# A change to a kernel

A Trainium2 kernel in Tile. Each change is traced through the code before it is run; then its result is given, and at the end why.

## The inputs

From the reference program:

~~~python
kernel_name = 'mk_adj_preln_d2_adj_512_d2737d'
def setup_inputs(seed: int = 0):
    np.random.seed(seed)
    _w = jnp.asarray
    def _rec_inputs():
        import jax
        import jax.numpy as jnp
        _gk = jax.random.key(seed)
        x = 7.22e-05 + 1 * jax.random.normal(jax.random.fold_in(_gk, 1), (64, 256, 512), jnp.float32)
        _a = jax.random.bernoulli(jax.random.fold_in(_gk, 2), 0.03125, (256, 256))
        _af = _a.astype(jnp.float32)
        adj = _af
        return x, adj
    x, adj = _rec_inputs()
    def _L0_gnn_setup():
        import jax, jax.numpy as jnp
        import numpy as np
        B, N, D = (8, 2048, 512)
        key = jax.random.key(seed)
        k1, k2, k3, k4, k5 = jax.random.split(key, 5)
        neuron_states = jax.random.normal(k1, (B, N, D), dtype=jnp.float32)
        adjacency = jax.random.randint(k2, (N, N), 0, 2).astype(jnp.float32)
        scale = 1.0 / np.sqrt(D)
        Wq = jax.random.normal(k3, (D, D), dtype=jnp.float32) * scale
        Wk = jax.random.normal(k4, (D, D), dtype=jnp.float32) * scale
        Wv = jax.random.normal(k5, (D, D), dtype=jnp.float32) * scale
        return {'neuron_states': neuron_states, 'adjacency': adjacency, 'Wq': Wq, 'Wk': Wk, 'Wv': Wv}
    _L0_gnn_all = _L0_gnn_setup()
    _L0_gnn_in = {k: v for k, v in _L0_gnn_all.items() if k in ('Wq', 'Wk', 'Wv', )}
    del _L0_gnn_all
    def _L1_gnn_setup():
        import jax, jax.numpy as jnp
        import numpy as np
        B, N, D, O = (8, 4096, 512, 512)
        key = jax.random.key(seed)
        k1, k2, k3, k4 = jax.random.split(key, 4)
        x = jax.random.normal(k1, (B, N, D), dtype=jnp.float32)
        adj = jax.random.uniform(k2, (N, N), dtype=jnp.float32)
        weight = jax.random.normal(k3, (D, O), dtype=jnp.float32) * 0.02
        bias = jax.random.normal(k4, (O,), dtype=jnp.float32) * 0.02
        return {'x': x, 'adj': adj, 'weight': weight, 'bias': bias}
    _L1_gnn_all = _L1_gnn_setup()
    _L1_gnn_in = {k: v for k, v in _L1_gnn_all.items() if k in ('weight', 'bias', )}
    del _L1_gnn_all
    return {
        "x": x,
        "adj": adj,
        "L0_gnn_Wq": _L0_gnn_in["Wq"],
        "L0_gnn_Wk": _L0_gnn_in["Wk"],
        "L0_gnn_Wv": _L0_gnn_in["Wv"],
        "L1_gnn_weight": _L1_gnn_in["weight"],
        "L1_gnn_bias": _L1_gnn_in["bias"],
    }
~~~

## The kernel

This version passes the check below. Parts that the changes do not touch are left out, as marked.

~~~python
from contextlib import ExitStack
import concourse.bass as bass
import concourse.tile as tile
from concourse import mybir
from concourse.bass import ts
from concourse.masks import make_identity
from concourse._compat import with_exitstack
F32 = mybir.dt.float32
F32R = mybir.dt.float32r
I32 = mybir.dt.int32
AF = mybir.ActivationFunctionType
ALU = mybir.AluOpType
EngineType = mybir.EngineType
EPS = 1e-5
@with_exitstack
def kernel_body(
    ctx: ExitStack,
    tc: tile.TileContext,
    x: bass.AP,
    adj: bass.AP,
    wq: bass.AP,
    wk: bass.AP,
# ... lines 23 to 26 left out
):
    nc = tc.nc
    P = 128
    B, N, D = x.shape
    DC = D // P
    NC = N // P
    NB = 2
    TC = NB * NC
    T = NB * N
    NP = B // NB
    HD = D // 2
    HT_ = T // 2
    HC = DC // 2
    S = 32
    xs = x.rearrange("(i b) (c p) d -> i p b c d", b=NB, p=P)
    outs = out.rearrange("(i b) (c p) d -> i p b c d", b=NB, p=P)
    const = ctx.enter_context(tc.tile_pool(name="const", bufs=1))
    twice = ctx.enter_context(tc.tile_pool(name="twice", bufs=2))
    work = ctx.enter_context(tc.tile_pool(name="work", bufs=1))
    small = ctx.enter_context(tc.tile_pool(name="small", bufs=3))
    ps_m = ctx.enter_context(tc.tile_pool(name="ps_m", bufs=8, space=bass.MemoryType.PSUM))
    X, H, HL, G, V, R, H2, Y, HL2, Y2, second_h, own_steps = ({} for _ in range(12))
    ring = [const.tile([P, NB, NC, D], F32, name=f"x_ring{n}") for n in range(5)]
    blocks = const.tile([P, TC, DC, P], F32, name="blocks")
    v_room = const.tile([P, D], F32, name="v_room")
    def load(i, queue=nc.sync):
        X[i] = ring[i % len(ring)]
        queue.dma_start(out=X[i], in_=xs[i])
    wq_sb = work.tile([P, DC, D], F32, tag="g", name="wq_sb")
    wk_sb = twice.tile([P, DC, D], F32, tag="v", name="wk_sb")
    wv_sb = work.tile([P, DC, D], F32, tag="h2", name="wv_sb")
    adj_sb = work.tile([P, NC, N], F32, tag="placed", name="adj_sb")
    w_sb = const.tile([P, DC, D], F32, name="w_sb")
    bias_bc = const.tile([P, D], F32, name="bias_bc")
# ... lines 61 to 65 left out
    ones = const.tile([P, 1], F32, name="ones")
    nc.gpsimd.memset(ones, 1.0)
    warm = work.tile([P, P], F32, tag="turned", name="warm")
    nc.gpsimd.memset(warm, 0.0)
    ident = const.tile([P, P], F32, name="ident")
    make_identity(nc, ident)
    def load_wv():
        nc.scalar.dma_start(out=wv_sb, in_=wv.rearrange("(c p) d -> p c d", p=P))
    def load_w_and_bias():
        nc.scalar.dma_start(out=w_sb, in_=weight.rearrange("(c p) d -> p c d", p=P))
        nc.scalar.dma_start(
            out=bias_bc, in_=bass.AP(tensor=bias.tensor, offset=bias.offset, ap=[[0, P], [1, D]])
        )
    def flat(t):
        return t.rearrange("p b c d -> p (b c) d")
    def right_blocks(w):
        return lambda j, k: w[:, j * HC : (j + 1) * HC, k * HD : (k + 1) * HD]
    def right_operands(b, t, engine=nc.vector):
        diff = t[3] if len(t) > 3 else b(0, 1)
        def sub(out, x, y):
            engine.tensor_tensor(out, x, y, ALU.subtract)
        steps = [
            lambda: sub(t[1], b(1, 1), b(0, 1)),
            lambda: sub(diff, b(0, 1), b(0, 0)),
            lambda: sub(t[0], b(1, 1), diff),
            lambda: sub(t[2], b(1, 0), t[0]),
        ]
        return {1: b(0, 0), 2: b(1, 0), 3: b(1, 1), 4: t[2], 5: diff, 6: t[0], 7: t[1]}, steps
    def weight_operands(w, name):
        t = const.tile([P, 3, HC, HD], F32, name=f"{name}_t")
        return right_operands(right_blocks(w), [t[:, n] for n in range(3)])
    def second_right(right, name):
        factors, steps = {}, []
        for n in (2, 3):
            t = const.tile([P, 3, P], F32, name=f"{name}_t{n}")
            factors[n], more = right_operands(
                lambda j, k, f=right[n]: f[:, j, ts(k, P)], [t[:, r] for r in range(3)], nc.gpsimd
            )
            steps += more
        return factors, steps
    def run(steps):
        for step in steps:
            step()
    def left_blocks(at):
        return lambda i, j: at[:, j * HC : (j + 1) * HC, i]
    def left_factors(a, s):
        v = nc.vector
        total = s[3] if len(s) > 3 else a(1, 0)
        steps = [
            lambda: v.tensor_sub(s[0], a(0, 0), a(1, 0)),
            lambda: v.tensor_add(total, a(1, 0), a(1, 1)),
            lambda: v.tensor_sub(s[1], total, a(0, 0)),
            lambda: v.tensor_sub(s[2], a(0, 1), s[1]),
        ]
        return {1: a(0, 0), 2: a(0, 1), 3: s[2], 4: a(1, 1), 5: total, 6: s[1], 7: s[0]}, steps
    def left_operands(pool, at, tag, i):
        s = pool.tile([P, 3, HC, HT_], F32, tag=tag, name=f"{tag}_{i}")
        return left_factors(left_blocks(at), [s[:, n] for n in range(3)])
    def winograd_steps(product, take, early=False):
        bank_a = ps_m.tile([P, 512], F32, tag="pm", name="bank_a")
        bank_c = ps_m.tile([P, 512], F32, tag="pm", name="bank_c")
        bank_b = ps_m.tile([P, 512], F32, tag="pm", name="bank_b")
        order = [
            (bank_a, 1, True, 0, 0, True),
            (bank_c, 5, True, 1, 1, True),
            (bank_a, 6, False, 0, 1, True),
            (bank_c, 3, False, 0, 1, False),
            (bank_a, 7, False, 1, 1, False),
            (bank_b, 2, True, 0, 0, False),
            (bank_a, 4, False, 1, 0, True),
        ]
        if early:
            order.insert(1, order.pop(5))
        def step(bank, n, start, i, k, first):
            product(bank, n, start)
            take(i, k, bank, first)
        return [(lambda args=args: step(*args)) for args in order]
    def two_levels(product, take, matmul, add):
        bank_a = ps_m.tile([P, 512], F32, tag="pm", name="bank_a")
        bank_c = ps_m.tile([P, 512], F32, tag="pm", name="bank_c")
        bank_d = ps_m.tile([P, 512], F32, tag="pm", name="bank_d")
        bank_e = ps_m.tile([P, 512], F32, tag="pm", name="bank_e")
        by_k = bank_d.rearrange("p (k s n) -> p k s n", k=2, s=2)
        at_b, at_c = by_k[:, :, 0], by_k[:, :, 1]
        at_a = bank_e[:, : 2 * P].rearrange("p (k n) -> p k n", k=2)
        def both(at, n, start=False):
            for k in range(2):
                matmul(at[:, k], k + 2, n, start and k == 0)
        def a1():
            product(bank_a, 1, True)
            take(0, 0, bank_a, True)
        def c5():
            product(bank_c, 5, True)
            take(1, 1, bank_c, True)
        def a6():
            product(bank_a, 6, False)
            take(0, 1, bank_a, True)
        def c():
            take(0, 1, bank_c, False)
        def a7():
            product(bank_a, 7, False)
            take(1, 1, bank_a, False)
        def a4():
            product(bank_a, 4, False)
            take(1, 0, bank_a, True)
        def g1():
            both(at_a, 1, True)
            both(at_c, 5, True)
            add(0, 0, at_a)
            add(1, 1, at_c)
        def g2():
            both(at_a, 6)
            both(at_c, 3)
            add(0, 1, at_a)
        def g3():
            both(at_a, 7)
            both(at_b, 2)
            add(1, 1, at_a)
            add(0, None, bank_d)
        def g4():
            both(at_a, 4)
            add(1, 0, at_a)
        return dict(a1=a1, c5=c5, a6=a6, c=c, a7=a7, a4=a4, g1=g1, g2=g2, g3=g3, g4=g4)
    def winograd(product, take, side={}, early=False):
        run_steps(winograd_steps(product, take, early), side)
    def run_steps(steps, side):
        for at, step in enumerate(steps):
            step()
            run(side.get(at, ()))
    def product_tokens_moving(left, right):
        def product(bank, n, start):
            for e in range(HC):
                for d in range(HC):
                    nc.tensor.matmul(
                        bank[:, e * HT_ : (e + 1) * HT_], right[n][:, d, ts(e, P)], left[n][:, d, :],
                        start=(start and e == 0 and d == 0), stop=(d == HC - 1),
                        skip_group_check=True,
                    )
        return product
    def product_weights_moving(left, right):
        def product(bank, n, start):
            for b in range(NB):
                for d in range(HC):
                    nc.tensor.matmul(
                        bank[:, b * HD : (b + 1) * HD], left[n][:, d, ts(b, P)], right[n][:, d, :],
                        start=(start and b == 0 and d == 0), stop=(d == HC - 1),
                        skip_group_check=True,
                    )
        return product
    def product_of_tokens(left, right):
        def product(bank, n, start):
            for b in range(NB):
                for d in range(HC):
                    nc.tensor.matmul(
                        bank[:, ts(b, P)], right[n][:, d, ts(b, P)], left[n][:, d, ts(b, P)],
                        start=(start and b == 0 and d == 0), stop=(d == HC - 1),
                        skip_group_check=True,
                    )
        return product
    def norm(src):
        st = small.tile([P, TC, 6], F32, tag="st", name="st")
        mv = small.tile([P, TC, 2], F32, tag="mv", name="mv")
        rs = small.tile([P, TC], F32, tag="rs", name="rs")
        nb = small.tile([P, TC], F32, tag="nb", name="nb")
        def chunk(c):
            nc.vector.bn_stats(st[:, c, :], src[:, c, :])
            nc.vector.bn_aggr(mv[:, c, :], st[:, c, :])
        def root():
            nc.vector.tensor_scalar(rs, mv[:, :, 1], 0.0, EPS, op0=ALU.max, op1=ALU.add)
            nc.scalar.activation(rs, rs, AF.Sqrt)
        def end():
            nc.vector.reciprocal(rs, rs)
            nc.vector.scalar_tensor_tensor(nb, mv[:, :, 0], -1.0, rs, op0=ALU.mult, op1=ALU.mult)
        def relu(dst, c):
            nc.scalar.activation(
                dst, src[:, c, :], AF.Relu, bias=nb[:, c : c + 1], scale=rs[:, c : c + 1]
            )
        return [(lambda c=c: chunk(c)) for c in range(TC)], root, end, relu
    def norm_by_scalar(src):
        sm = small.tile([P, TC], F32, tag="sm", name="sm")
        sq = small.tile([P, TC], F32, tag="sq", name="sq")
        rs = small.tile([P, TC], F32, tag="rs", name="rs")
        nb = small.tile([P, TC], F32, tag="nb", name="nb")
        scratch = blocks.rearrange("p c d e -> p (c d e)")[:, 3 * D :]
        def total(c):
            nc.scalar.activation(scratch, src[:, c, :], AF.Copy, accum_out=sm[:, c : c + 1])
        def mean():
            nc.vector.tensor_single_scalar(sm, sm, -1.0 / D, op=ALU.mult)
        def square(c):
            nc.scalar.activation(
                scratch, src[:, c, :], AF.Square, bias=sm[:, c : c + 1], accum_out=sq[:, c : c + 1]
            )
        def root():
            nc.vector.tensor_scalar(sq, sq, 0.0, EPS * D, op0=ALU.max, op1=ALU.add)
            nc.scalar.activation(rs, sq, AF.Sqrt, scale=1.0 / D)
        def end():
            nc.vector.reciprocal(rs, rs)
            nc.vector.tensor_tensor(nb, sm, rs, ALU.mult)
        def relu(dst, c):
            nc.scalar.activation(
                dst, src[:, c, :], AF.Relu, bias=nb[:, c : c + 1], scale=rs[:, c : c + 1]
            )
        def each(f):
            return [(lambda c=c: f(c)) for c in range(TC)]
        return each(total), mean, each(square), root, end, relu
    def ln0(i):
        if i == 0:
            H[i] = blocks.rearrange("p c d e -> p c (d e)")
        else:
            H[i] = work.tile([P, TC, D], F32, tag="hy", name=f"h_{i}")
        h = H[i]
        chunks, root, end, relu = norm(flat(X[i]))
        return chunks, root, end, [(lambda c=c: relu(h[:, c, :], c)) for c in range(TC)]
    def relus_of_h(i, relu):
        H[i] = h = work.tile([P, TC, D], F32, tag="hy", name=f"h_{i}")
        return [(lambda c=c: relu(h[:, c, :], c)) for c in range(TC)]
    def new_ht(i):
        hh = twice.tile([P, DC * NC + 3 * HC, HT_], F32, tag="ht", name=f"ht_{i}")
        ht = hh[:, : DC * NC].rearrange("p (d h) n -> p d h n", h=NC)
        pair = hh[:, DC * NC : DC * NC + 2 * HC].rearrange("p (d e) n -> p d e n", e=2)
        HL[i], sums = left_factors(left_blocks(ht), [hh[:, DC * NC + 2 * HC :], pair[:, :, 1], pair[:, :, 0]])
        def second():
            room = work.tile([P, 4, 2, P], F32, tag="hs2", name=f"hs2_{i}")
            two = hh[:, HC * NC : DC * NC + 2 * HC].rearrange("p (w d e) n -> p w d e n", w=2, e=2)
            factors, steps = left_factors(
                lambda b, d: two[:, :, d, 0, ts(b, P)], [room[:, n] for n in range(4)]
            )
            HL2[i] = {k: {n: f[:, k - 2] for n, f in factors.items()} for k in (2, 3)}
            return steps
        second_h[i] = second
        return ht, sums
    def transposes_by_matmul(i):
        h = H.pop(i)
        ht, sums = new_ht(i)
        for d in range(DC):
            pt = ps_m.tile([P, T], F32, tag="pm", name="pt")
            for half in range(NC):
                for b in range(NB):
                    nc.tensor.transpose(
                        pt[:, ts(half * NB + b, P)], h[:, b * NC + half, ts(d, P)], ident
                    )
            nc.scalar.copy(ht[:, d].rearrange("p h t -> p (h t)"), pt)
        return sums
    def place_blocks(i):
        h = H.pop(i)
        hv = h.rearrange("p c (d e) -> p c d e", e=P)
        for j in range(P // S):
            for k in range(P // S):
                nc.sync.dma_start(
                    out=blocks[ts(j, S), :, :, ts(k, S)], in_=hv[ts(k, S), :, :, ts(j, S)]
                )
    def transpose_blocks(i):
        ht, sums = new_ht(i)
        by_half = blocks.rearrange("p (b h) d n -> p b h d n", b=NB)
        def step(d, half):
            nc.vector.transpose(
                ht[:, d, half].rearrange("p (b n) -> p b n", b=NB), by_half[:, :, half, d]
            )
        return [(lambda d=d, k=k: step(d, k)) for d in range(DC) for k in range(NC)], sums
    def g_product(i):
        g = work.tile([P, DC, NC, HT_], F32, tag="g", name=f"g_{i}")
        G[i] = g
        def take(t, k, bank, first):
            dst = g[:, k * HC : (k + 1) * HC, t, :]
            src = bank.rearrange("p (e t) -> p e t", e=HC)
            if first:
                nc.scalar.copy(dst, src)
            else:
                nc.vector.tensor_add(dst, src, dst)
        return product_tokens_moving(HL[i], m_right), take
    def project_g(i, side={}):
        winograd(*g_product(i), side)
    def g_by_two_levels(i):
        product, take = g_product(i)
        g = G[i].rearrange("p (k e) t n -> p k e t n", k=2)
        def matmul(out, k, n, start):
            nc.tensor.matmul(
                out, m_second[k][n], HL2[i][k][n], start=start, stop=True, skip_group_check=True
            )
        def add(b, e, sums):
            if e is None:
                dst, sums = G_all[:, :, 0, ts(b, P)], sums.rearrange("p (c n) -> p c n", c=DC)
            else:
                dst = g[:, :, e, 0, ts(b, P)]
            nc.vector.tensor_add(dst, sums, dst)
        G_all = G[i]
        return two_levels(product, take, matmul, add)
    def spare_blocks():
        room = blocks.rearrange("p c d e -> p (c d e)")
        return [room[:, ts(n, 512)].rearrange("p (a b) -> p a b", a=2) for n in range(3)]
    def g_operands(i, room=None):
        g = G[i]
        if room is None:
            t = work.tile([P, 3, HC, HT_], F32, tag="ys", name=f"gt_{i}")
            room = [t[:, n] for n in range(3)]
        G[i], steps = right_operands(lambda j, k: g[:, j * HC : (j + 1) * HC, k], room)
        return steps
    def v_products(i):
        V[i] = twice.tile([P, NB, NC, D], F32, tag="v", name=f"v_{i}")
        def take(t, k, bank, first):
            dst = V[i][:, :, t, k * HD : (k + 1) * HD]
            src = bank.rearrange("p (b e) -> p b e", b=NB)
            if first:
                nc.scalar.copy(dst, src)
            else:
                nc.vector.tensor_add(dst, src, dst)
        return product_weights_moving(HL[i], wv_right), take
    def project_v(i, side={}):
        winograd(*v_products(i), side)
    def second_weights_moving(left, right, x):
        def matmul(out, k, n, start):
            nc.tensor.matmul(
                out, left[k][n], right[k][n], start=start, stop=True, skip_group_check=True
            )
        def add(b, e, sums):
            if e is None:
                dst = x[:, b, 0, :]
            else:
                dst = x[:, b, 0, :].rearrange("p (k e n) -> p k e n", k=2, e=2)[:, :, e]
            nc.vector.tensor_add(dst, sums, dst)
        return matmul, add
    def v_by_two_levels(i):
        products = v_products(i)
        return two_levels(*products, *second_weights_moving(HL2[i], wv_second, V[i]))
    def scores(i, side={}, by_matmul=False, inside=False, own=False):
        left, right = HL.pop(i), G.pop(i)
        rel = work.tile([P, NB, NC, N], F32, tag="rel", name=f"rel_{i}")
        placed = work.tile([P, NB, NC, NC, P], F32, tag="placed", name=f"placed_{i}")
        turned = work.tile([P, NB, NC, NC, P], F32, tag="turned", name=f"turned_{i}")
        rn = small.tile([P, NB, NC], F32, tag="rn", name="rn")
        R[i] = turned, rel, placed
        def take(t, k, bank, first):
            dst = rel[:, :, k, ts(t, P)]
            src = bank[:, :HT_].rearrange("p (b m) -> p b m", b=NB)
            if first:
                nc.scalar.copy(dst, src)
            else:
                nc.vector.tensor_add(dst, src, dst)
        def mask(k):
            nc.vector.tensor_mul(
                rel[:, :, k], rel[:, :, k], adjt_sb[:, k : k + 1, :].to_broadcast([P, NB, N])
            )
        def square_sum(b, k):
            nc.scalar.activation(
                placed[:, b, k].rearrange("p t n -> p (t n)"), rel[:, b, k], AF.Square,
                accum_out=rn[:, b, k : k + 1],
            )
        def root():
            nc.scalar.activation(rn, rn, AF.Sqrt)
        def inverse():
            nc.vector.reciprocal(rn, rn)
        def scale(b, k):
            nc.scalar.activation(rel[:, b, k], rel[:, b, k], AF.Copy, scale=rn[:, b, k : k + 1])
        rv = rel.rearrange("p b k (t m) -> p (b k t) m", m=P)
        pv = placed.rearrange("p b k t n -> p (b k t) n")
        def place():
            for j in range(P // S):
                for k in range(P // S):
                    if j != k or not own:
                        nc.sync.dma_start(
                            out=pv[ts(j, S), :, ts(k, S)], in_=rv[ts(k, S), :, ts(j, S)]
                        )
        def stay(j):
            nc.scalar.copy(pv[ts(j, S), :, ts(j, S)], rv[ts(j, S), :, ts(j, S)])
        own_steps[i] = [(lambda j=j: stay(j)) for j in range(P // S)]
        def turn(b, k):
            nc.vector.transpose(turned[:, b, :, k], placed[:, b, k])
        def each(f):
            return [(lambda b=b, k=k: f(b, k)) for k in range(NC) for b in range(NB)]
        def turn_at_once():
            for b in range(NB):
                pt = ps_m.tile([P, T], F32, tag="pm", name="pr")
                for t in range(NC):
                    for k in range(NC):
                        nc.tensor.transpose(
                            pt[:, ts(t * NC + k, P)], rel[:, b, k, ts(t, P)], ident
                        )
                nc.scalar.copy(turned[:, b].rearrange("p t k n -> p (t k n)"), pt)
        masks, squares = [lambda: mask(0), lambda: mask(1)], each(square_sum)
        if inside:
            side = by_slot(side, {5: masks[1:], 6: squares[2:]})
            masks, squares = masks[:1], squares[:2]
        winograd(product_of_tokens(left, right), take, side)
        if by_matmul:
            return masks, squares, root, inverse, rn, turn_at_once
# ... lines 451 to 454 left out
    def attend(i, side={}, scale=None):
        rel, v, xt = R.pop(i)[0], flat(V.pop(i)), flat(X[i])
        for b in range(NB):
            for n in range(NC):
                c = b * NC + n
                pm = ps_m.tile([P, 512], F32, tag="pm", name="pu")
                for m in range(NC):
                    nc.tensor.matmul(
                        pm[:, :D], rel[:, b, m, n], v[:, b * NC + m, :],
                        start=(m == 0), stop=(m == NC - 1),
                    )
                if scale is None:
                    nc.vector.tensor_add(xt[:, c, :], pm[:, :D], xt[:, c, :])
                else:
                    nc.vector.scalar_tensor_tensor(
                        xt[:, c, :], pm[:, :D], scale[:, b, n : n + 1], xt[:, c, :],
                        op0=ALU.mult, op1=ALU.add,
                    )
                run(side.get(c, ()))
    def attend_operands(i):
        turned, rel, placed = R.pop(i)
        v, spare = V.pop(i), placed.rearrange("p b k t n -> p (b k t n)")
        t = [
            r.rearrange("p (b n) -> p b n", b=NB) for r in (spare[:, :D], v_room, spare[:, D:])
        ]
        room = rel.rearrange("p b k m -> p (b k m)")
        left, left_steps = left_factors(
            lambda n, m: turned[:, :, m, n],
            [room[:, ts(j, HT_)].rearrange("p (b n) -> p b n", b=NB) for j in range(3)],
        )
        right, right_steps = right_operands(
            lambda m, k: v[:, :, m, ts(k, HD)], t
        )
        R[i] = left, right
        return right_steps, left_steps
    def attend_steps(i):
        xt, (left, right) = X[i], R.pop(i)
        def product(bank, n, start):
            for b in range(NB):
                nc.tensor.matmul(
                    bank[:, ts(b, HD)], left[n][:, b], right[n][:, b],
                    start=(start and b == 0), stop=True, skip_group_check=True,
                )
        def take(t, k, bank, first):
            dst = xt[:, :, t, ts(k, HD)]
            nc.vector.tensor_add(dst, bank.rearrange("p (b e) -> p b e", b=NB), dst)
        return winograd_steps(product, take)
    def attend_and_v(i, mixed, v, side):
        one, five, six, three, seven, two, four = attend_steps(i)
        run_steps([
            lambda: run([one, mixed["g4"]]),
            lambda: run([five, v["g1"]]),
            lambda: run([six, v["a7"]]),
            lambda: run([three, v["g2"]]),
            lambda: run([two, v["a4"]]),
            lambda: run([seven, v["g3"]]),
            lambda: run([four, v["g4"]]),
        ], side)
    def ln1(i, exact):
        xt = flat(X[i])
        chunks, root, end, relu = norm(xt)
        H2[i] = work.tile([P, 2, TC, D], F32R if exact else F32, tag="h2", name=f"h2_{i}")
        dst, whole_h = H2[i], {}
        if not exact:
            H2[i] = dst[:, 0]
        def relu_of(c):
            if exact:
                if not whole_h:
                    room = work.tile([P, 2, D], F32, tag="turned", name="h2c")
                    whole_h.update((n, room[:, n % 2]) for n in range(TC))
            relu(whole_h[c] if exact else dst[:, 0, c, :], c)
        def upper(c):
            if exact:
                nc.scalar.copy(dst[:, 0, c, :], whole_h[c])
        def lower(c):
            if exact:
                nc.vector.tensor_sub(dst[:, 1, c, :], whole_h[c], dst[:, 0, c, :].bitcast(F32))
        def each(f):
            return [(lambda c=c: f(c)) for c in range(TC)]
        return chunks, root, end, each(relu_of), each(upper), each(lower)
    def add_bias(i):
        xt = flat(X[i])
        add = nc.gpsimd.tensor_tensor
        return [
            (lambda c=c: add(xt[:, c, :], xt[:, c, :], bias_bc, ALU.add)) for c in range(TC)
        ]
    def gather_steps(i, exact):
        h2 = H2.pop(i)
        if exact:
            terms = [(h2[:, s], adjt_r[:, m, :], m) for m in range(NC) for s in range(2)]
        else:
            terms = [(h2, adjt_sb[:, m, :], m) for m in range(NC)]
        y = work.tile([P, DC, NC, NB, P], F32, tag="hy", name=f"yt_{i}")
        def step(b, d0):
            pm = ps_m.tile([P, 2, N], F32, tag="pm", name="py")
            for d in range(2):
                for n, (left, right, m) in enumerate(terms):
                    nc.tensor.matmul(
                        pm[:, d, :], left[:, b * NC + m, ts(d0 + d, P)], right,
                        start=(n == 0), stop=(n == len(terms) - 1),
                    )
            nc.scalar.copy(
                y[:, d0 : d0 + 2, :, b, :], pm.rearrange("p d (h n) -> p d h n", h=NC)
            )
        Y[i], sums = left_operands(work, y.rearrange("p d h b n -> p d h (b n)"), "ys", i)
        return [(lambda b=b, d0=d0: step(b, d0)) for d0 in range(0, DC, 2) for b in range(NB)], sums
    def gather(i, exact, side={}):
        steps, sums = gather_steps(i, exact)
        run_steps(steps, side)
        return sums
    def second_of_y(i, pool_tag="h2"):
        room = work.tile([P, 2, 3, P], F32, tag=pool_tag, name=f"ys2_{i}")
        factors, steps = {}, []
        for k in (2, 3):
            factors[k], more = left_factors(
                lambda b, d, f=Y[i][k]: f[:, d, ts(b, P)], [room[:, k - 2, n] for n in range(3)]
            )
            steps.append(more)
        Y2[i] = factors
        return steps[0][:2] + steps[1][:2] + steps[0][2:] + steps[1][2:]
    def mix_by_two_levels(i):
        xt = X.pop(i)
        last = i + 1 == NP
        def take(t, k, bank, first):
            block = (slice(None), slice(None), t, slice(k * HD, (k + 1) * HD))
            nc.vector.tensor_add(xt[block], bank.rearrange("p (b e) -> p b e", b=NB), xt[block])
            if last and (t, k) not in ((0, 0), (0, 1)):
                taken.append((t, k))
                if taken.count((t, k)) == (2 if k else 1):
                    nc.sync.dma_start(out=outs[i][block], in_=xt[block])
        taken = []
        product = product_weights_moving(Y.pop(i), w_right)
        matmul, add = second_weights_moving(Y2.pop(i), w_second, xt)
        steps = two_levels(product, take, matmul, add)
        def third():
            steps_g3()
            if last:
                nc.sync.dma_start(out=outs[i][:, 0, 0, :], in_=xt[:, 0, 0, :])
        def fourth():
            steps_g4()
            if last:
                nc.sync.dma_start(out=outs[i][:, 1, 0, :], in_=xt[:, 1, 0, :])
            else:
                nc.gpsimd.dma_start(out=outs[i], in_=xt)
        steps_g3, steps_g4 = steps["g3"], steps["g4"]
        steps.update(g3=third, g4=fourth)
        return steps
    def by_slot(*works):
        side = {}
        for work_items in works:
            for n, items in work_items.items():
                side[n] = side.get(n, []) + list(items)
        return side
    def layer_1(parts):
        root, end, relus, uppers, lowers = parts
        return {
            0: [root, end, relus[0], relus[1]],
            1: [uppers[0], uppers[1]],
            2: [lowers[0], relus[2], lowers[1], relus[3]],
            3: [uppers[2], uppers[3]],
            4: [lowers[2]],
            5: [lowers[3]],
        }
    def before_pairs():
        root_table = small.tile([P, 1], F32, tag="rt", name="root_table")
        nc.scalar.activation(root_table, ones, AF.Sqrt)
        pz = ps_m.tile([P, 512], F32, tag="pm", name="pz")
        for _ in range(8):
            nc.tensor.matmul(pz[:, :P], warm, warm, start=True, stop=True)
        m_rooms = work.tile([P, 3, HC, HT_], F32, tag="ys", name="m_rooms")
        m_room = work.tile([P, 4, 2, P], F32, tag="hs2", name="m_room")
# ... lines 626 to 630 left out
        wk_t = work.tile([P, 4, HC, HD], F32, tag="hy", name="wk_t")
        m_factors, right_steps = right_operands(right_blocks(wk_sb), [wk_t[:, n] for n in range(4)])
        low = work.tile([P, NC * N], I32, tag="rel", name="low")
        stats, root, end, relus = ln0(0)
        def look():
            nc.vector.tensor_single_scalar(
                low, adj_sb.rearrange("p c n -> p (c n)").bitcast(I32), 0xFFF, op=ALU.bitwise_and
            )
            nc.vector.tensor_reduce(low_max, low, axis=mybir.AxisListType.X, op=ALU.max)
            pf = ps_m.tile([P, 512], F32, tag="pm", name="pf")
            nc.tensor.matmul(pf[0:1, 0:1], low_max, ones, start=True, stop=True)
            nc.vector.tensor_copy(low_any, pf[0:1, 0:1])
        def transpose_adj():
            pt = ps_m.tile([P, 512], F32, tag="pm", name="pta")
            for m in range(NC):
                for n in range(NC):
                    nc.tensor.transpose(
                        pt[:, m * N + n * P : m * N + (n + 1) * P], adj_sb[:, n, ts(m, P)], ident
                    )
            nc.scalar.copy(adjt_sb, pt[:, : NC * N].rearrange("p (m n) -> p m n", m=NC))
        def transpose_wv():
            for d in range(DC):
                pt = ps_m.tile([P, 512], F32, tag="pm", name="ptw")
                for e in range(DC):
                    nc.tensor.transpose(pt[:, ts(e, P)], wv_sb[:, e, ts(d, P)], ident)
                if d < HC:
                    nc.scalar.copy(wvt_sb[:, d, :], pt[:, :D])
                else:
                    nc.vector.tensor_copy(wvt_sb[:, d, :], pt[:, :D])
        def take(t, k, bank, first):
            dst = m_sb[:, t * HC : (t + 1) * HC, k * HD : (k + 1) * HD]
            src = bank.rearrange("p (c e) -> p c e", c=HC)
            if first:
                nc.scalar.copy(dst, src)
            else:
                nc.vector.tensor_add(dst, src, dst)
# ... lines 667 to 678 left out
    adjt_sb = const.tile([P, NC, N], F32, name="adjt_sb")
    adjt_r = const.tile([P, NC, N], F32R, name="adjt_r")
    low_max = const.tile([P, 1], F32, name="low_max")
    low_any = const.tile([1, 1], I32, name="low_any")
    m_sb = const.tile([P, DC, D], F32, name="m_sb")
    wvt_sb = const.tile([P, DC, D], F32, name="wvt_sb")
    m_right, m_steps = weight_operands(m_sb, "m")
    wv_right, wv_steps = weight_operands(wvt_sb, "wv")
    w_right, w_steps = weight_operands(w_sb, "w")
    m_second, m_second_steps = second_right(m_right, "m2")
    wv_second, wv_second_steps = second_right(wv_right, "wv2")
    w_second, w_second_steps = second_right(w_right, "w2")
    in_order = {EngineType.PE, EngineType.DVE, EngineType.Activation}
    with tc.manual_schedule(engines=in_order):
# ... lines 693 to 695 left out
    def pairs(exact):
        with tc.manual_schedule(engines=in_order):
            state = first_pairs(exact)
            for i in range(1, NP - 3):
                state = steady(i, exact, *state)
            last_pairs(exact, *state)
    def g_and_v(i, side):
        g, v = g_by_two_levels(i), v_by_two_levels(i)
        run_steps([
            g["a1"], g["c5"], lambda: run([g["a6"], g["g1"]]), v["a1"],
            lambda: run([g["c"], g["a7"], g["g2"]]), v["c5"], lambda: run([g["a4"], g["g3"]]),
        ], side)
        return g, v
    def mix_and_v(i, g, v, side):
        m = mix_by_two_levels(i)
        run_steps([
            m["a1"], m["c5"], lambda: run([m["a6"], m["c"]]), lambda: run([m["g1"], v["a6"]]),
            lambda: run([m["a7"], m["g2"], g["g4"], v["c"]]), lambda: run([m["a4"], m["g3"]]),
        ], side)
        return m
    def first_pairs(exact):
        sums = transposes_by_matmul(0)
        stats, root, end, relus = ln0(1)
        run(sums)
        project_g(0, {
            0: stats[0:1] + [lambda: load(3, nc.scalar)],
# ... lines 722 to 728 left out
        stats, root, end, relus = ln0(2)
# ... lines 730 to 733 left out
        masks, squares, norm_root, inverse, scales, place, turns = scores(0, {
            0: turned1[2:4], 1: turned1[4:6], 2: turned1[6:8], 3: relus[0:1] + sums1[0:1],
            4: relus[1:2] + sums1[1:2], 5: relus[2:3], 6: relus[3:4],
        })
        place_blocks(2)
        stats, root, end, relus = ln0(3)
# ... lines 740 to 753 left out
        place_blocks(3)
        run(wv_second_steps)
        masks, squares, norm_root, inverse, scales, place, turns = scores(1, {
            0: sums2[1:2], 1: sums2[2:3], 2: sums2[3:4],
        })
        stats, *parts = ln1(0, exact)
        h_second = second_h.pop(2)()
        attend(0, by_slot({c: [stats[c]] for c in range(TC)}, {
            0: masks[0:1], 1: masks[1:2] + squares[0:2], 2: squares[2:4] + [norm_root],
        }))
        turned3, sums3 = transpose_blocks(3)
        if exact:
            nc.vector.tensor_copy(adjt_r, adjt_sb)
        g, v = g_and_v(2, by_slot(layer_1(parts), {
            1: h_second + [inverse], 2: turned3[0:4], 3: scales + [place],
            4: add_bias(0) + turned3[4:6], 5: turned3[6:8], 6: sums3[0:1],
        }))
        v_steps, rel_steps = attend_operands(1)
        y_products, y_steps = gather_steps(0, exact)
        run_steps(y_products, {
            0: sums3[1:3], 1: sums3[3:4], 2: y_steps[0:1], 3: v_steps[0:1],
        })
        y_second = second_of_y(0)
# ... lines 777 to 784 left out
    def steady(i, exact, relu0, v_last, mixed, v):
        gs = g_operands(i + 1)
        relus0 = relus_of_h(i + 3, relu0)
        stats, root, end, relus, uppers, lowers = ln1(i, exact)
        halves = [stats[b * NC + t] for t in range(NC) for b in range(NB)]
        attend_and_v(i, mixed, v, {
            0: relus0[0:2] + v_last, 1: relus0[2:4] + gs[0:1], 2: gs[1:2],
            3: gs[2:3], 4: gs[3:4] + halves[0:1], 5: halves[1:2],
        })
        place_blocks(i + 3)
        if i + 4 < NP:
            load(i + 4)
        HL2.pop(i + 1)
        h_second = second_h.pop(i + 2)()
        masks, squares, norm_root, inverse, scales, place, turns = scores(i + 1, {
            0: halves[2:3], 1: halves[3:4] + h_second[0:1], 2: [root] + h_second[1:4],
            3: [end] + relus[0:1], 4: relus[1:2],
        }, inside=True, own=True)
        turned, sums = transpose_blocks(i + 3)
        v_steps, rel_steps = attend_operands(i + 1)
        g, v = g_and_v(i + 2, {
            0: masks + squares + [norm_root] + turned[0:4] + [inverse] + scales + [place],
            1: uppers[0:2] + lowers[0:2],
            2: relus[2:4],
            3: uppers[2:4] + turned[4:8],
            4: lowers[2:3] + sums[0:1] + add_bias(i),
            5: own_steps[i + 1][0:2] + lowers[3:4] + sums[1:3],
            6: own_steps[i + 1][2:4] + sums[3:4] + v_steps[0:1],
        })
        y_products, y_steps = gather_steps(i, exact)
        run_steps(y_products, {0: v_steps[1:2], 2: y_steps[0:1], 3: turns})
        y_second = second_of_y(i)
        totals, row_squares, mean, root0, end0, relu0 = [], [], [], [], [], None
        if i + 4 < NP:
            totals, *middle, relu0 = norm_by_scalar(flat(X[i + 4]))
# ... lines 820 to 828 left out
    def last_pairs(exact, relu0, v_last, mixed, v):
        a, b, c = NP - 3, NP - 2, NP - 1
        gs = g_operands(b)
        stats, root, end, relus, uppers, lowers = ln1(a, exact)
        halves = [stats[e * NC + t] for t in range(NC) for e in range(NB)]
        attend_and_v(a, mixed, v, {
            0: v_last, 1: gs[0:1], 2: gs[1:2], 3: gs[2:3], 4: gs[3:4] + halves[0:1],
            5: halves[1:2],
        })
        h_second = second_h.pop(c)()
        masks, squares, norm_root, inverse, scales, place, turns = scores(b, {
            0: halves[2:3], 1: halves[3:4] + h_second[0:1], 2: [root] + h_second[1:4],
            3: [end] + relus[0:1], 4: relus[1:2],
        }, inside=True)
        g, v = g_and_v(c, {
            0: masks + squares + [norm_root, inverse] + scales + [place],
            1: uppers[0:2] + lowers[0:2],
            2: relus[2:4],
            3: uppers[2:4],
            4: lowers[2:3] + add_bias(a),
            5: lowers[3:4],
        })
        y_steps = gather(a, exact)
        g["g4"]()
        gs = g_operands(c, spare_blocks())
        run_steps([v["a6"], v["g1"], v["a7"], v["g2"], v["a4"], v["g3"]], {
            0: gs[0:2] + [v["c"]], 1: gs[2:3], 2: gs[3:4], 3: y_steps[0:1], 4: y_steps[1:3],
            5: y_steps[3:4] + turns,
        })
        y_second = second_of_y(a, "hs2")
        masks, squares, norm_root, inverse, rn, turn_at_once = scores(
            c, {0: [v["g4"]], 1: y_second[0:4], 2: y_second[4:8]}, by_matmul=True
        )
# ... lines 862 to 866 left out
        root, end, relus, uppers, lowers = parts
# ... lines 868 to 885 left out
        root, end, relus, uppers, lowers = parts
# ... lines 887 to 894 left out
        run_steps(y_products, {0: [m["g4"]], 2: y_steps[0:1]})
# ... lines 896 to 906 left out
    H[0] = first[1]
    with either.Else():
        pairs(False)
_INS = ["x", "adj", "L0_gnn_Wq", "L0_gnn_Wk", "L0_gnn_Wv", "L1_gnn_weight", "L1_gnn_bias"]
_OUTS = [((64, 256, 512), "float32")]
def kernel(**inputs):
# ... lines 913 to 919 left out
    for name in _INS:
        a = _np.ascontiguousarray(inputs[name])
        arrays[f"in_{name}_dram"] = a
        args.append(nc.dram_tensor(f"in_{name}_dram", a.shape, _mybir.dt.from_np(a.dtype), kind="ExternalInput").ap())
    for i, (shape, dtype) in enumerate(_OUTS):
        dt = _mybir.dt.from_np(_np.dtype(dtype))
        args.append(nc.dram_tensor(f"out_{i}_dram", shape, dt, kind="ExternalOutput").ap())
# ... lines 927 to 932 left out
~~~

## The check

Each version is built for the chip and then run in the instruction-level simulator with its race detector on. The run must end, and the outputs must be finite and agree with the reference within bounds. A version can fail by a data race, a semaphore race, a deadlock, NaN or inf, wrong values, a read of memory that it has not written, or a refusal by the build. The simulator fills memory that was never written with NaN and refuses most reads of bytes that still belong to an earlier tile. Tile gives a tile its slot at its first write; tiles of one tag take their slots in the order in which the code first writes them, while other ready work may be reordered; a deadlock over slots is found when the kernel is built.

## Change 1, to the kernel above

~~~diff
--- before.py
+++ after.py
@@ -45,7 +45,7 @@
     work = ctx.enter_context(tc.tile_pool(name="work", bufs=1))
     small = ctx.enter_context(tc.tile_pool(name="small", bufs=3))
     ps_m = ctx.enter_context(tc.tile_pool(name="ps_m", bufs=8, space=bass.MemoryType.PSUM))
-    X, H, HL, G, V, R, H2, Y, HL2, Y2, second_h, own_steps = ({} for _ in range(12))
+    X, H, HL, G, V, R, H2, Y, HL2, Y2, second_h, own_steps, late = ({} for _ in range(13))
     ring = [const.tile([P, NB, NC, D], F32, name=f"x_ring{n}") for n in range(5)]
     blocks = const.tile([P, TC, DC, P], F32, name="blocks")
     v_room = const.tile([P, D], F32, name="v_room")
@@ -94,12 +94,14 @@
     def weight_operands(w, name):
         t = const.tile([P, 3, HC, HD], F32, name=f"{name}_t")
         return right_operands(right_blocks(w), [t[:, n] for n in range(3)])
-    def second_right(right, name):
+    def second_right(right, name, room=None):
         factors, steps = {}, []
-        for n in (2, 3):
-            t = const.tile([P, 3, P], F32, name=f"{name}_t{n}")
+        for n in (2, 3) if room is None else (2, 3, 4):
+            rooms = 3 if n < 4 else 2
+            t = const.tile([P, rooms, P], F32, name=f"{name}_t{n}")
+            t = [t[:, r] for r in range(rooms)] + [room]
             factors[n], more = right_operands(
-                lambda j, k, f=right[n]: f[:, j, ts(k, P)], [t[:, r] for r in range(3)], nc.gpsimd
+                lambda j, k, f=right[n]: f[:, j, ts(k, P)], t[:3], nc.gpsimd
             )
             steps += more
         return factors, steps
@@ -140,7 +142,7 @@
             product(bank, n, start)
             take(i, k, bank, first)
         return [(lambda args=args: step(*args)) for args in order]
-    def two_levels(product, take, matmul, add):
+    def two_levels(product, take, matmul, add, add_to_four=None):
         bank_a = ps_m.tile([P, 512], F32, tag="pm", name="bank_a")
         bank_c = ps_m.tile([P, 512], F32, tag="pm", name="bank_c")
         bank_d = ps_m.tile([P, 512], F32, tag="pm", name="bank_d")
@@ -185,7 +187,26 @@
         def g4():
             both(at_a, 4)
             add(1, 0, at_a)
-        return dict(a1=a1, c5=c5, a6=a6, c=c, a7=a7, a4=a4, g1=g1, g2=g2, g3=g3, g4=g4)
+        four_a, four_c = bank_e[:, 2 * P : 3 * P], bank_e[:, 3 * P :]
+        def h1():
+            for n, at in ((2, 0), (3, 2), (4, 1)):
+                matmul(bank_a[:, ts(at, P)], 4, n, False)
+            matmul(four_a, 4, 1, False)
+            matmul(four_c, 4, 5, False)
+            take(1, 0, bank_a, True)
+        def h1_sums():
+            add_to_four(0, 0, four_a)
+            add_to_four(None, 1, four_c)
+        def h2():
+            matmul(four_a, 4, 6, False)
+            add_to_four(0, 1, four_a)
+        def h3():
+            matmul(four_a, 4, 7, False)
+            add_to_four(1, None, four_a)
+        return dict(
+            a1=a1, c5=c5, a6=a6, c=c, a7=a7, a4=a4, g1=g1, g2=g2, g3=g3, g4=g4,
+            h1=h1, h1_sums=h1_sums, h2=h2, h3=h3,
+        )
     def winograd(product, take, side={}, early=False):
         run_steps(winograd_steps(product, take, early), side)
     def run_steps(steps, side):
@@ -291,7 +312,11 @@
                 lambda b, d: two[:, :, d, 0, ts(b, P)], [room[:, n] for n in range(4)]
             )
             HL2[i] = {k: {n: f[:, k - 2] for n, f in factors.items()} for k in (2, 3)}
-            return steps
+            four = work.tile([P, 4, P], F32, tag="ys", name=f"h4_{i}")
+            HL2[i][4], more = left_factors(
+                lambda b, d: HL[i][4][:, d, ts(b, P)], [four[:, n] for n in range(4)]
+            )
+            return steps, more
         second_h[i] = second
         return ht, sums
     def transposes_by_matmul(i):
@@ -349,7 +374,17 @@
                 dst = g[:, :, e, 0, ts(b, P)]
             nc.vector.tensor_add(dst, sums, dst)
         G_all = G[i]
-        return two_levels(product, take, matmul, add)
+        def add_to_four(b, e, sums):
+            if b is None:
+                dst = G_all[:, e, 1, :].rearrange("p (b n) -> p b n", b=NB)
+            elif e is None:
+                dst = G_all[:, :HC, 1, ts(b, P)]
+            else:
+                dst = G_all[:, e, 1, ts(b, P)]
+            if b is None or e is None:
+                sums = sums.unsqueeze(1).to_broadcast([P, 2, P])
+            nc.vector.tensor_add(dst, sums, dst)
+        return two_levels(product, take, matmul, add, add_to_four)
     def spare_blocks():
         room = blocks.rearrange("p c d e -> p (c d e)")
         return [room[:, ts(n, 512)].rearrange("p (a b) -> p a b", a=2) for n in range(3)]
@@ -438,7 +473,7 @@
                 for t in range(NC):
                     for k in range(NC):
                         nc.tensor.transpose(
-                            pt[:, ts(t * NC + k, P)], rel[:, b, k, ts(t, P)], ident
+                            pt[:, ts(t * NC + k, P)], rel[:, b, k, ts(t, P)], v_room[:, :P]
                         )
                 nc.scalar.copy(turned[:, b].rearrange("p t k n -> p (t k n)"), pt)
         masks, squares = [lambda: mask(0), lambda: mask(1)], each(square_sum)
@@ -685,7 +720,7 @@
     m_right, m_steps = weight_operands(m_sb, "m")
     wv_right, wv_steps = weight_operands(wvt_sb, "wv")
     w_right, w_steps = weight_operands(w_sb, "w")
-    m_second, m_second_steps = second_right(m_right, "m2")
+    m_second, m_second_steps = second_right(m_right, "m2", ident)
     wv_second, wv_second_steps = second_right(wv_right, "wv2")
     w_second, w_second_steps = second_right(w_right, "w2")
     in_order = {EngineType.PE, EngineType.DVE, EngineType.Activation}
@@ -703,14 +738,16 @@
         g, v = g_by_two_levels(i), v_by_two_levels(i)
         run_steps([
             g["a1"], g["c5"], lambda: run([g["a6"], g["g1"]]), v["a1"],
-            lambda: run([g["c"], g["a7"], g["g2"]]), v["c5"], lambda: run([g["a4"], g["g3"]]),
-        ], side)
+            lambda: run([g["c"], g["a7"], g["g2"]]), v["c5"], lambda: run([g["h1"], g["g3"]]),
+        ], by_slot(side, {6: [g["h1_sums"]]}))
         return g, v
     def mix_and_v(i, g, v, side):
         m = mix_by_two_levels(i)
         run_steps([
-            m["a1"], m["c5"], lambda: run([m["a6"], m["c"]]), lambda: run([m["g1"], v["a6"]]),
-            lambda: run([m["a7"], m["g2"], g["g4"], v["c"]]), lambda: run([m["a4"], m["g3"]]),
+            m["a1"], lambda: run([m["c5"], g["h2"]]), lambda: run([m["a6"], m["c"]]),
+            lambda: run([m["g1"], v["a6"]]),
+            lambda: run([m["a7"], m["g2"], g["h3"], g["g4"], v["c"]]),
+            lambda: run([m["a4"], m["g3"]]),
         ], side)
         return m
     def first_pairs(exact):
@@ -757,7 +794,7 @@
             0: sums2[1:2], 1: sums2[2:3], 2: sums2[3:4],
         })
         stats, *parts = ln1(0, exact)
-        h_second = second_h.pop(2)()
+        h_second, h_four = second_h.pop(2)()
         attend(0, by_slot({c: [stats[c]] for c in range(TC)}, {
             0: masks[0:1], 1: masks[1:2] + squares[0:2], 2: squares[2:4] + [norm_root],
         }))
@@ -765,7 +802,7 @@
         if exact:
             nc.vector.tensor_copy(adjt_r, adjt_sb)
         g, v = g_and_v(2, by_slot(layer_1(parts), {
-            1: h_second + [inverse], 2: turned3[0:4], 3: scales + [place],
+            1: h_second + [inverse] + h_four, 2: turned3[0:4], 3: scales + [place],
             4: add_bias(0) + turned3[4:6], 5: turned3[6:8], 6: sums3[0:1],
         }))
         v_steps, rel_steps = attend_operands(1)
@@ -795,21 +832,23 @@
         if i + 4 < NP:
             load(i + 4)
         HL2.pop(i + 1)
-        h_second = second_h.pop(i + 2)()
+        h_second, h_four = second_h.pop(i + 2)()
+        sums = late.pop(i + 2, [])
         masks, squares, norm_root, inverse, scales, place, turns = scores(i + 1, {
-            0: halves[2:3], 1: halves[3:4] + h_second[0:1], 2: [root] + h_second[1:4],
+            0: halves[2:3], 1: halves[3:4] + sums[0:1], 2: [root] + sums[1:2],
             3: [end] + relus[0:1], 4: relus[1:2],
         }, inside=True, own=True)
         turned, sums = transpose_blocks(i + 3)
+        late[i + 3] = sums[2:4]
         v_steps, rel_steps = attend_operands(i + 1)
         g, v = g_and_v(i + 2, {
-            0: masks + squares + [norm_root] + turned[0:4] + [inverse] + scales + [place],
-            1: uppers[0:2] + lowers[0:2],
+            0: masks + squares + [norm_root] + h_second + [inverse] + scales + [place],
+            1: uppers[0:2] + h_four + turned[0:4] + lowers[0:2],
             2: relus[2:4],
             3: uppers[2:4] + turned[4:8],
             4: lowers[2:3] + sums[0:1] + add_bias(i),
-            5: own_steps[i + 1][0:2] + lowers[3:4] + sums[1:3],
-            6: own_steps[i + 1][2:4] + sums[3:4] + v_steps[0:1],
+            5: own_steps[i + 1][0:2] + lowers[3:4] + sums[1:2],
+            6: own_steps[i + 1][2:4] + v_steps[0:1],
         })
         y_products, y_steps = gather_steps(i, exact)
         run_steps(y_products, {0: v_steps[1:2], 2: y_steps[0:1], 3: turns})
@@ -835,21 +874,22 @@
             0: v_last, 1: gs[0:1], 2: gs[1:2], 3: gs[2:3], 4: gs[3:4] + halves[0:1],
             5: halves[1:2],
         })
-        h_second = second_h.pop(c)()
+        h_second, h_four = second_h.pop(c)()
+        sums = late.pop(c)
         masks, squares, norm_root, inverse, scales, place, turns = scores(b, {
-            0: halves[2:3], 1: halves[3:4] + h_second[0:1], 2: [root] + h_second[1:4],
+            0: halves[2:3], 1: halves[3:4] + sums[0:1], 2: [root] + sums[1:2],
             3: [end] + relus[0:1], 4: relus[1:2],
         }, inside=True)
         g, v = g_and_v(c, {
-            0: masks + squares + [norm_root, inverse] + scales + [place],
-            1: uppers[0:2] + lowers[0:2],
+            0: masks + squares + [norm_root] + h_second + [inverse] + scales + [place],
+            1: uppers[0:2] + h_four + lowers[0:2],
             2: relus[2:4],
             3: uppers[2:4],
             4: lowers[2:3] + add_bias(a),
             5: lowers[3:4],
         })
         y_steps = gather(a, exact)
-        g["g4"]()
+        run([g["h2"], g["h3"], g["g4"], lambda: make_identity(nc, v_room[:, :P])])
         gs = g_operands(c, spare_blocks())
         run_steps([v["a6"], v["g1"], v["a7"], v["g2"], v["a4"], v["g3"]], {
             0: gs[0:2] + [v["c"]], 1: gs[2:3], 2: gs[3:4], 3: y_steps[0:1], 4: y_steps[1:3],
~~~

### Trace

1. Hunks in order.
- A `late` dict is added.
- `second_right` takes `room`; with it a third group n=4 uses two new 512-byte blocks plus `ident` as third block.
- `two_levels` gains `four_a`/`four_c` (`bank_e` columns 256–383, 384–511) and h1, h1_sums, h2, h3.
- `second()` writes a new tile `h4_{i}`, `[P,4,P]`, pool `work`, tag `ys`, and returns two lists.
- `g_by_two_levels` gets `add_to_four`.
- `turn_at_once` transposes against `v_room[:, :P]`.
- `m_second` gets `ident`.
- `g_and_v` uses h1 instead of a4, plus h1_sums. `mix_and_v` inserts g h2 and h3.
- first_pairs, steady and last_pairs move h_second, h_four, turned and sums; last_pairs rebuilds an identity in `v_room`.

2. Is `t[:3]` right? For n=2,3 the list is three own blocks plus `room`, cut to three. For n=4 it is two blocks plus `ident`, so `sub(t[2], b(1, 0), t[0])` overwrites `ident`. It also changes `m_right[4]` block (0,1) in place through `diff`. The whole `m_right[4]` was read by g's a4, which `g_and_v` no longer calls. The line that runs `m_second_steps` is left out, so its place relative to `transposes_by_matmul(0)` cannot be checked. The late user, `turn_at_once`, now reads `v_room`, written by `make_identity` after the gather of pair a.

3. Do the four-sums compute the product? The bank_a columns for g are e*256 + b*128, so slot = 2e+b. Second-level C00 = P1+P2, C01 = P1+P6+P5+P3, C10 = P1+P6+P7+P4, C11 = P1+P6+P7+P5. h1 puts n=2 in slot 0, n=3 in slot 2, n=4 in slot 1, which matches. P1 goes to (0,0); P5 goes to e=1 for both b; P1+P6 goes to (0,1); P1+P6+P7 goes to b=1 for both e. The arithmetic holds.

4. Are the bits of `bank_e` columns 256–511 clear before h1? `both(at_a, 1, True)` starts with k==0. By the Trainium skill's PSUM page, that clears the whole bank over the written quadrants. g1 is in slot 2 and h1 in slot 6, with no start in `bank_e` between. The first `four_a` and `four_c` matmuls overwrite, and h2 and h3 accumulate. The added operand shapes are [P,2,128] on both sides, one PSUM input each, on VectorE: legal.

5. Are the late sums complete before use? steady(1) pops late[3] with default [], since first_pairs ran all of sums3. It stores late[4] = sums[2:4]. steady(2) runs them in scores slots 1 and 2, before h_second in g_and_v slot 0 and before a6. steady(28) stores late[31]; `late.pop(c)` with c=31 finds it. The lists in scores' side were sliced before `sums` was rebound. h_four calls `HL[i][4]` lazily, and HL is popped only in the later scores(i). This place is sound.

6. How long does `h4` hold tag `ys`, bufs=1? Other users are `gt_{i}` from `g_operands` and `ys_{i}` from `gather_steps` (`left_operands(work, ..., "ys", i)`). Take steady(1):
- gt_2 is written in attend_and_v(1) and last read by scores(2).
- h4_3 is first written by h_four in g_and_v(3), slot 1, after gt_2's readers. This hand-over is fine.
- Reads of h4_3: h1 reads n=3 (a written room, s[2]) and n=5 (s[3]); h2 reads n=6 = s[1]; h3 reads n=7 = s[0].
- h2 and h3 are called for such a pair only inside `mix_and_v`, which comes after the gather, because it needs Y[1].

7. What writes `ys` between? `run_steps(y_products, {0: v_steps[1:2], 2: y_steps[0:1], 3: turns})` issues y_steps[0], which is `v.tensor_sub(s[0], a(0, 0), a(1, 0))` on VectorE, with s = ys_1. This is the first write of ys_1, so it must obtain the only slot, held by h4_3 until g's h3 matmul has read it.

8. Can TensorE reach h3 first? The engines PE, DVE and Activation are under `manual_schedule(engines=in_order)`, so code order holds on each. The TensorE order in `mix_and_v` is m a1, m c5, g h2, m a6, m g1, v a6, m a7, m g2, g h3. m c5 reads Y[1][5] = a(1,0) summed in place by y_steps[1], and m a6 reads Y[1][6] = s[1] in ys_1 from y_steps[2]. Both are VectorE steps behind y_steps[0].
   The ring is: y_steps[0] waits for the slot, the slot waits for h3, h3 stands behind m a6, and m a6 waits for y_steps[2], which stands behind y_steps[0]. Even if m c5 were ignored, m a6 closes the ring by data inside ys_1 itself.

9. Might the size or pool break the ring? h4 needs 2048 bytes and ys 6144, but one tag with bufs=1 is one slot whatever the sizes, so they cannot sit side by side. Might another order avoid it? VectorE is in the in-order set, so y_steps[0] cannot move past m's sums.

10. Does it occur earlier? first_pairs has `h_four` in g_and_v(2) slot 1, then `2: y_steps[0:1]` in the gather of pair 0. The following mix call is in left-out lines, yet h2 and h3 of pair 2 exist only in `mix_and_v`, so the same ring forms there with h4_2 and ys_0. In last_pairs the order is different: `gather(a, exact)` only returns y_steps, and g h2 and h3 run before them, so that place closes cleanly.

11. Other places: `hs2` is written later than before, after its previous readers in attend_and_v, so no ring comes from it. The const growth is 1024 bytes; the total cannot be formed from the printed lines.

12. Weighing: the timing of `ident`'s overwrite is open, and a fault there would show only at run time. The ring over the single `ys` slot is certain in every steady trip and is met while building, before any number exists. The forecast is a slot deadlock found by the build.

Verdict before the run: it deadlocks (chance of passing: 4 in 100).

### Result

The version deadlocked.

~~~text
DeadlockException: Deadlock detected!
Tile ys_0_915 (needed by I-949, InstTensorTensor from kernel.py::117) is waiting for a slot of tag 'ys' of pool 'work' (bufs=1); all of that tag's slots are held by h4_2_755.
If the tiles on a line above must be live at the same time, raise bufs= for their tag or give some of them another tag.
  line 967, in kernel: with _tile.TileContext(nc) as tc:
~~~

## Trying a fix

Steps 8 and 10 found this ring: in the message `ys_0_915` needs the one `ys` slot (bufs=1) that `h4_2_755` holds. The repair tried here issues `h2` and `h3` before `y_steps[0:1]`, in both gathers; a separate tag would need 2048 more bytes.

~~~diff
--- before.py
+++ after.py
@@ -745,7 +745,7 @@
         m = mix_by_two_levels(i)
         run_steps([
-            m["a1"], lambda: run([m["c5"], g["h2"]]), lambda: run([m["a6"], m["c"]]),
+            m["a1"], m["c5"], lambda: run([m["a6"], m["c"]]),
             lambda: run([m["g1"], v["a6"]]),
-            lambda: run([m["a7"], m["g2"], g["h3"], g["g4"], v["c"]]),
+            lambda: run([m["a7"], m["g2"], g["g4"], v["c"]]),
             lambda: run([m["a4"], m["g3"]]),
         ], side)
@@ -809,5 +809,5 @@
         y_products, y_steps = gather_steps(0, exact)
         run_steps(y_products, {
-            0: sums3[1:3], 1: sums3[3:4], 2: y_steps[0:1], 3: v_steps[0:1],
+            0: sums3[1:3] + [g["h2"]], 1: sums3[3:4] + [g["h3"]], 2: y_steps[0:1], 3: v_steps[0:1],
         })
         y_second = second_of_y(0)
@@ -852,5 +852,7 @@
         })
         y_products, y_steps = gather_steps(i, exact)
-        run_steps(y_products, {0: v_steps[1:2], 2: y_steps[0:1], 3: turns})
+        run_steps(y_products, {
+            0: v_steps[1:2] + [g["h2"]], 1: [g["h3"]], 2: y_steps[0:1], 3: turns,
+        })
         y_second = second_of_y(i)
         totals, row_squares, mean, root0, end0, relu0 = [], [], [], [], [], None
~~~

The last read of `h4`, in `h3`, now precedes the first write of `ys` on every engine's order, and `h1_sums` precedes `h2`. `bank_e` keeps its bits and stays held until `g4`, as before. No memory is added. What remains open is the left-out line that runs `m_second_steps`: if it overwrites `ident` or `m_right[4]` before their last use, the run fails the check. That is the main risk. Chance of passing: 83 in 100.

The patched version passed the check.

The pass confirms that issuing `h2` and `h3` before `y_steps[0:1]` removes the ring; the patched version was not run on a chip. The patch cures the fault for the check and keeps the fourth-block split. It gives up placing those two steps among the products of `mix_and_v`. The two gather hunks were tested together, so neither is proven alone. `last_pairs` already has this order. The text before the run is wrong in "on every engine's order": the last read of `h4` is a TensorE matmul and the first write of `ys` is a VectorE subtraction, so no single engine's order holds both. What the patch does is put `h3` on TensorE ahead of the products of `mix_and_v` that need `y_steps`, so the slot can be freed while `y_steps[0]` waits for it.

## Why change 1 failed

The rule, from the code and the message, is that the slot of a one-slot tag passes on only after the last use of its holder. Before the change nothing in `ys` was live across the gather: `g["a4"]` read level-one factors from the `ht` tile, and the products in `scores` that read `gt_{i}` were issued before the gather.

On a chip. The build stops while the instructions are being ordered, so no program exists and nothing reaches a chip.

The trace in hindsight. The forecast was right, by the right cause. Steps 7 and 8 decided it; step 10 put the first occurrence in first_pairs.

Step 4 is false in "The added operand shapes are [P,2,128] on both sides": only `add_to_four(None, 1, four_c)` and `add_to_four(1, None, four_a)` broadcast; the (0,0) and (0,1) adds are [P,128]. Step 6 is false in listing only `gt_{i}` and `ys_{i}` as the tag's other users: `m_rooms` has it too.

Steps 8 and 10 rest on left-out `mix_and_v` calls. The doubt of step 2, the overwrite of `ident`, stands unchanged in the patched version, which passed, so it fails nothing in the check. Step 2 is false in that the place of `m_second_steps` relative to `transposes_by_matmul(0)` "cannot be checked": before the change those steps already subtracted in place in `m_right[2]` and `m_right[3]`, which `project_g(0)` reads whole, so the kernel that passes must run them after those products, and `transposes_by_matmul(0)` stands before them.

To carry over. When a new tile joins a tag, find its last use and the first write of the tile that must take its slot, then check whether that last use waits, through data or through the order of an in-order engine, for that write or for anything that stands behind it.
